# Reordering of the projection phase into one table of steps with hand-assigned PSUM banks and narrower PE waits, and separate load semaphores for the first batch group

A Trainium2 kernel in raw Bass, reviewed for correctness before it was run.

## The reference

~~~python
import numpy as np
import jax
import jax.numpy as jnp
def _softmax(x, axis=-1):
    return jax.nn.softmax(x, axis=axis)
def _gelu(x):
    return jax.nn.gelu(x, approximate=True)
def _silu(x):
    return jax.nn.silu(x)
def _sigmoid(x):
    return jax.nn.sigmoid(x)
def _layernorm(x, axis=-1, eps=1e-05):
    m = jnp.mean(x, axis=axis, keepdims=True)
    v = jnp.var(x, axis=axis, keepdims=True)
    return (x - m) / jnp.sqrt(v + eps)
def _scatter_add(tgt, idx, src, axis=0):
    return tgt.at[idx].add(src)
def _segment_sum(src, seg, n):
    return jax.ops.segment_sum(src, seg, n)
kernel_name = 'mk_xattn_seq_d1_seqx_r2_4e2fd5'
def setup_inputs(seed: int=0):
    np.random.seed(seed)
    _w = jnp.asarray
    def _rec_inputs():
        import jax
        import jax.numpy as jnp
        _rk = jax.random.key(seed)
        x = 7.22e-05 + 1 * jax.random.normal(jax.random.fold_in(_rk, 1), (32, 512, 512), jnp.float32)
        _lenS = 512 - jax.random.randint(jax.random.fold_in(_rk, 7), (32,), 0, max(1, 512 // 4) + 1, jnp.int32)
        _lenS2 = 512 - jax.random.randint(jax.random.fold_in(_rk, 8), (32,), 0, max(1, 512 // 4) + 1, jnp.int32)
        _ctx_1024P = jax.random.normal(jax.random.fold_in(_rk, 11), (32, 16, 512), jnp.float32)
        _ctx_1024c = jax.random.dirichlet(jax.random.fold_in(_rk, 511), 0.3 * jnp.ones((16,), jnp.float32), (32, 512))
        _ctx_1024t = jnp.einsum('bsk,bkd->bsd', _ctx_1024c, _ctx_1024P)
        _ctx_1024t = _ctx_1024t * jax.lax.rsqrt(jnp.mean(jnp.square(_ctx_1024t)) + 1e-12) * 0.953939
        ctx_1024 = 4.13588e-05 + 0.999923 * (_ctx_1024t + 0.3 * jax.random.normal(jax.random.fold_in(_rk, 611), (32, 512, 512), jnp.float32))
        return (x, ctx_1024)
    x, ctx_1024 = _rec_inputs()
    def _L0_xattn_setup():
        import jax, jax.numpy as jnp
        import numpy as np
        NH = 16
        key = jax.random.key(seed)
        ks = jax.random.split(key, 5)
        B, N, D = (4, 1024, 512)
        return {'tgt': jax.random.normal(ks[0], (B, N, D), dtype=jnp.float32), 'memory': jax.random.normal(ks[1], (B, N, D), dtype=jnp.float32), 'Wq': jax.random.normal(ks[2], (D, D), dtype=jnp.float32) * (1.0 / np.sqrt(D)), 'Wk': jax.random.normal(ks[3], (D, D), dtype=jnp.float32) * (1.0 / np.sqrt(D)), 'Wv': jax.random.normal(ks[4], (D, D), dtype=jnp.float32) * (1.0 / np.sqrt(D))}
    _L0_xattn_all = _L0_xattn_setup()
    _L0_xattn_in = {k: v for k, v in _L0_xattn_all.items() if k in ('Wq', 'Wk', 'Wv')}
    del _L0_xattn_all
    return {'x': x, 'ctx_1024': ctx_1024, 'L0_xattn_Wq': _L0_xattn_in['Wq'], 'L0_xattn_Wk': _L0_xattn_in['Wk'], 'L0_xattn_Wv': _L0_xattn_in['Wv']}
def reference(x, ctx_1024, L0_xattn_Wq, L0_xattn_Wk, L0_xattn_Wv):
    import jax
    import jax.numpy as jnp
    def _L0_xattn_ref(tgt, memory, Wq, Wk, Wv):
        import jax, jax.numpy as jnp
        import numpy as np
        NH = 16
        B, N, D = tgt.shape
        dk = D // NH
        scale = 1.0 / np.sqrt(dk)
        q = (tgt @ Wq.T).reshape(B, N, NH, dk).transpose(0, 2, 1, 3)
        k = (memory @ Wk.T).reshape(B, N, NH, dk).transpose(0, 2, 1, 3)
        v = (memory @ Wv.T).reshape(B, N, NH, dk).transpose(0, 2, 1, 3)
        scores = jnp.einsum('bhqd,bhkd->bhqk', q, k) * scale
        probs = jax.nn.softmax(scores, axis=-1)
        att = jnp.einsum('bhqk,bhkd->bhqd', probs, v)
        att = att.transpose(0, 2, 1, 3).reshape(B, N, D)
        tgt2 = att[0]
        return tgt + tgt2
    x = _L0_xattn_ref(x, ctx_1024, L0_xattn_Wq, L0_xattn_Wk, L0_xattn_Wv)
    return x
_drawn_inputs = setup_inputs
def setup_inputs(seed=0):
    import zlib
    import numpy as np
    out = dict(_drawn_inputs(seed))
    spreads = {}
    factors = {}
    for name, (base, spread) in spreads.items():
        noise = np.random.default_rng([zlib.crc32(name.encode()), seed]).standard_normal(out[name].shape)
        drawn = base * np.exp(spread * noise) if base else spread * noise
        out[name] = jnp.asarray(drawn.astype(out[name].dtype))
    for name, factor in factors.items():
        out[name] = (out[name] * factor).astype(out[name].dtype)
    return out
~~~

## The kernel before

This version passed the check below.

~~~python
from contextlib import ExitStack
import concourse.bass as bass
from concourse import mybir
F32 = mybir.dt.float32
F32R = mybir.dt.float32r
ALU = mybir.AluOpType
ACT = mybir.ActivationFunctionType
AX_X = mybir.AxisListType.X
P = 128
HEADS = 16
DK = 32
HPG = P // DK
BPG = 4
def cross_attention_add(nc, x, ctx, wq, wk, wv, out):
    B, N, D = x.shape
    T = N // P
    C = D // P
    HG = HEADS // HPG
    G = B // BPG
    RING = G - 1
    HALF = D // 2
    HALF_HEADS, HALF_GROUPS, HALF_TILES = HEADS // 2, HG // 2, HALF // P
    AHEAD = 3
    MAX_AHEAD = 2
    S_BANKS = AHEAD + 1
    PT_SLOTS = HPG + 2
    Q_SLOTS = 2 * HPG
    SCALE = float(DK) ** -0.5
    HI, LO = 0, 1
    PASSES = ((HI, HI), (HI, LO), (LO, HI))
    DVE_GROUPS = (0, 2, 4, 6)
    POOL_GROUPS = (1, 3, 5, 7)
    assert T == 4 and C == 4 and HG == 4 and N == 512 and D == HEADS * DK
    x_rows = x.rearrange("b (j p) d -> p j b d", p=P)
    out_rows = out.rearrange("b (j p) d -> p j b d", p=P)
    with ExitStack() as stack:
        def sb(name, shape, dtype=F32, where=stack):
            return where.enter_context(nc.sbuf_tensor(name, shape, dtype))
        def sem(name):
            return stack.enter_context(nc.semaphore(name))
        x_first = sb("x_first", [P, T, BPG, D])
        RAW_KQ, RAW_V_WQ_T, WK_T, X0_T, WV_T, CTX_T = range(RING, RING + 6)
        CTX_RAW = RING - 1
        with ExitStack() as early:
            sb("slots_before_wk_t", [P, WK_T, BPG, D], where=early)
            wk_t = sb("wk_t", [P, 2, C, HALF], F32R, where=early)
            sb("slots_before_wv_t", [P, WV_T - X0_T, BPG, D], where=early)
            wv_t = sb("wv_t", [P, 2, C, HALF], F32R, where=early)
            ctx_t = sb("ctx_t", [P, 2, C, N], F32R, where=early)
        ring = sb("ring", [P, 2 * RING, BPG, D])
        ctx_raw = ring[:, CTX_RAW, :, :]
        wk_raw, wq_raw = ring[:, RAW_KQ, 0:HALF_TILES, :], ring[:, RAW_KQ, HALF_TILES:, :]
        wv_raw = ring[:, RAW_V_WQ_T, 0:HALF_TILES, :]
        wq_t = ring[:, RAW_V_WQ_T, HALF_TILES:, :].rearrange("p a (c n) -> p (a c) n", n=HALF)
        x0_t = ring[:, X0_T, :, :]
        ident = sb("ident", [P, P])
        q_t = sb("q_t", [P, HG, N])
        q_diag = sb("q_diag", [P, 2, Q_SLOTS, P], F32R)
        k_t = sb("k_t", [P, 2, HG, N], F32R)
        v = sb("v", [P, T, D])
        probs = sb("probs", [P, 2, N])
        probs_t = sb("probs_t", [P, PT_SLOTS, T, P])
        att_t = sb("att_t", [P, HG, P])
        att = sb("att", [P, D])
        neg_max = sb("neg_max", [P, HEADS])
        row_sum = sb("row_sum", [P, HEADS])
        recip = sb("recip", [P, HEADS])
        bank = stack.enter_context(nc.psum_tensor("bank", [P, 8, 512], F32))
        PT_BANK, ATT_T_BANK, ATT_BANK = S_BANKS, S_BANKS + 2, S_BANKS + 3
        att_t_ps = bank[:, ATT_T_BANK, :].rearrange("p (g n) -> p g n", g=HG)
        att_ps = bank[:, ATT_BANK, :]
        ctx_loaded, wk_loaded, x0_loaded, wq_loaded, wv_loaded = (
            sem(n) for n in ("ctx_loaded", "wk_loaded", "x0_loaded", "wq_loaded", "wv_loaded"))
        loaded = [sem(f"loaded{g}") for g in range(G)]
        added = [sem(f"added{g}") for g in range(G)]
        stored = [sem(f"stored{g}") for g in range(G)]
        ident_ready, q_zeroed = sem("ident_ready"), sem("q_zeroed")
        bank_filled, dve_evacuated, act_evacuated = sem("bank_filled"), sem("dve_evacuated"), sem("act_evacuated")
        q_hi_ready, q_lo_ready = sem("q_hi_ready"), sem("q_lo_ready")
        scores_ready, max_ready, exp_ready = sem("scores_ready"), sem("max_ready"), sem("exp_ready")
        transposed, probs_t_ready = sem("transposed"), sem("probs_t_ready")
        att_t_summed, att_t_ready = sem("att_t_summed"), sem("att_t_ready")
        att_back, recip_ready, att_ready, att_ps_ready = (
            sem("att_back"), sem("recip_ready"), sem("att_ready"), sem("att_ps_ready"))
        jobs = []
        def job(kind, i, half, how):
            jobs.append((kind, i, half, how))
        phase_end = {}
        for half in range(2):
            for i in range(HALF_TILES):
                job("wq_t", i, half, ("dve", "act")[i % 2])
            phase_end["wq_t", half] = len(jobs)
            if half == 0:
                for c in range(C):
                    job("x0_t", c, 0, ("dve", "act")[c % 2])
            for i in range(HALF_GROUPS):
                job("queries", i, half, "act")
            phase_end["queries", half] = len(jobs)
            if half == 0:
                for c in range(C):
                    job("ctx_t", c, 0, "split")
                phase_end["ctx_t", 0] = len(jobs)
            for i in range(HALF_TILES):
                job("wk_t", i, half, "split")
            phase_end["wk_t", half] = len(jobs)
            for i in range(HALF_GROUPS):
                job("keys", i, half, "split")
            phase_end["keys", half] = len(jobs)
            for i in range(HALF_TILES):
                job("wv_t", i, half, "split")
            phase_end["wv_t", half] = len(jobs)
            for i in range(T // 2):
                job("values", i, half, "dve")
            phase_end["values", half] = len(jobs)
        first_half = range(0, phase_end["values", 0])
        job_bank = []
        for n, (kind, i, half, _) in enumerate(jobs):
            if half == 0:
                job_bank.append(PT_BANK + (n - phase_end["keys", 0]) if n >= phase_end["keys", 0] else n % 8)
            elif n < phase_end["keys", 1]:
                job_bank.append((n - first_half.stop) % ATT_T_BANK)
            else:
                job_bank.append(S_BANKS - 1 + (n - phase_end["keys", 1]) % 3)
        by_act = [how in ("split", "act") for *_, how in jobs]
        by_dve = [how in ("split", "dve") for *_, how in jobs]
        def emptied(eng, n):
            eng.wait_ge(act_evacuated, sum(by_act[:n]))
            eng.wait_ge(dve_evacuated, sum(by_dve[:n]))
        def job_dest(n):
            kind, i, half, _ = jobs[n]
            ps = bank[:, job_bank[n], :]
            two = ps.rearrange("p (a n) -> p a n", a=2)
            if kind == "ctx_t":
                return [ctx_t[:, part, i, :] for part in (HI, LO)], ps
            if kind in ("wk_t", "wv_t"):
                w = wk_t if kind == "wk_t" else wv_t
                return [w[:, part, 2 * i:2 * i + 2, :] for part in (HI, LO)], two
            if kind == "keys":
                return [k_t[:, part, half * HALF_GROUPS + i, :] for part in (HI, LO)], ps
            if kind == "x0_t":
                return [x0_t[:, i, :]], ps
            if kind == "wq_t":
                return [wq_t[:, 2 * i:2 * i + 2, :]], two
            if kind == "queries":
                return [q_t[:, half * HALF_GROUPS + i, :]], ps
            return [v[:, 2 * i:2 * i + 2, half * HALF:(half + 1) * HALF]], two
        def unit(j, half=1):
            return j + half
        def unit_cols(j, half):
            return slice(half * HALF, (half + 1) * HALF) if isinstance(j, int) and j == 0 else slice(0, D)
        def x_slot(j, g, cols=slice(0, D)):
            if g == 0:
                return x_first[:, j, :, cols]
            return ring[:, (j % 2) * RING + (g - 1), :, cols]
        def laid_out_at(first, last_head, more):
            return [h for h in range(HPG // 2, HEADS, HPG)
                    if first <= h < last_head and (h + Q_SLOTS < HEADS and first == 0 and last_head == HEADS
                                                   or h + Q_SLOTS >= HEADS and more)]
        block = stack.enter_context(nc.Block())
        @block.sync
        def _(sp):
            def load(j, g):
                if g == 0:
                    sp.dma_start(x_first[:, j, 1:BPG, :], x_rows[:, j, 1:BPG, :]).then_inc(loaded[0], 16)
                else:
                    sp.dma_start(x_slot(j, g), x_rows[:, j, g * BPG:(g + 1) * BPG, :]).then_inc(loaded[g], 16)
            def load_weights(half, w, to, loads):
                rows = w[half * HALF:(half + 1) * HALF, :]
                sp.dma_start(to, rows.rearrange("(t p) d -> p t d", p=P)).then_inc(loads, 16)
            def store(j, g, half=1):
                sp.wait_ge(added[g], unit(j, half) + 1)
                cols = unit_cols(j, half)
                sp.dma_start(out_rows[:, j, g * BPG:(g + 1) * BPG, cols], x_slot(j, g, cols)).then_inc(stored[g], 16)
            def reload(j, g):
                sp.wait_ge(stored[g], (unit(j) + 1) * 16)
                sp.wait_ge(loaded[g], (j + 2) * 16)
                load(j + 2, g)
            load_weights(0, wq, wq_raw, wq_loaded)
            sp.dma_start(x_first[:, :, 0, :], x_rows[:, :, 0, :]).then_inc(x0_loaded, 16)
            sp.dma_start(ctx_raw, ctx[0].rearrange("(t p) d -> p t d", p=P)).then_inc(ctx_loaded, 16)
            load_weights(0, wk, wk_raw, wk_loaded)
            load_weights(0, wv, wv_raw, wv_loaded)
            load(0, 0)
            for g in range(1, G):
                if g - 1 == CTX_RAW:
                    sp.wait_ge(bank_filled, phase_end["ctx_t", 0])
                load(0, g)
            sp.wait_ge(bank_filled, phase_end["wv_t", 0])
            load_weights(1, wq, wq_raw, wq_loaded)
            load_weights(1, wk, wk_raw, wk_loaded)
            load_weights(1, wv, wv_raw, wv_loaded)
            for j in range(1, T):
                sp.wait_ge(loaded[0], j * 16)
                load(j, 0)
            for g in range(G):
                store(0, g, 0)
            held_until = {RAW_KQ: phase_end["wk_t", 1], RAW_V_WQ_T: phase_end["wv_t", 1], WK_T: phase_end["keys", 1],
                          X0_T: phase_end["queries", 1]}
            for g in range(1, G):
                sp.wait_ge(bank_filled, held_until.get(RING + g - 1, len(jobs)))
                sp.wait_ge(loaded[g], 16)
                load(1, g)
            LAG = 2
            for j in range(2):
                for g in range(G):
                    store(j, g)
                    if g - LAG >= 1:
                        reload(j, g - LAG)
                for g in range(G - LAG, G):
                    reload(j, g)
            with sp.Fori(2, T) as j:
                for g in range(G):
                    store(j, g)
            for g in range(G):
                sp.wait_ge(stored[g], (unit(T - 1) + 1) * 16)
        @block.gpsimd
        def _(pool):
            nc.gpsimd.memset(ident[:, :], 0.0).then_inc(ident_ready, 1)
            pool.wait_ge(ident_ready, 1)
            nc.gpsimd.affine_select(out=ident[:, :], in_=ident[:, :], compare_op=ALU.not_equal, fill=1.0, base=0,
                                    pattern=[[-1, P]], channel_multiplier=1).then_inc(ident_ready, 1)
            nc.gpsimd.memset(q_diag[:, :, :, :].bitcast(F32), 0.0).then_inc(q_zeroed, 1)
            def add_unit(j, half=1):
                cols = unit_cols(j, half)
                pool.wait_ge(att_ready, unit(j, half) + 1)
                for g in POOL_GROUPS:
                    pool.wait_ge(loaded[g], (j + 1) * 16)
                    xs = x_slot(j, g, cols)
                    a = att[:, cols]
                    nc.gpsimd.tensor_tensor(xs, xs, a.unsqueeze(1).to_broadcast([P, BPG, a.shape[1]]),
                                            ALU.add).then_inc(added[g], 1)
            add_unit(0, 0)
            add_unit(0, 1)
            with pool.Fori(1, T) as j:
                add_unit(j)
        @block.tensor
        def _(pe):
            mm = nc.tensor.matmul
            inputs = {("ctx_t", 0): ctx_loaded, ("wk_t", 0): wk_loaded, ("x0_t", 0): x0_loaded, ("wq_t", 0): wq_loaded,
                      ("wv_t", 0): wv_loaded}
            used = {}
            def project(n):
                kind, i, half, _ = jobs[n]
                ps = bank[:, job_bank[n], :]
                if (kind, i) in inputs:
                    pe.wait_ge(inputs[kind, i], 16 * (half + 1))
                if i == 0 and kind in ("keys", "queries", "values"):
                    emptied(pe, n)
                elif job_bank[n] in used:
                    emptied(pe, used[job_bank[n]] + 1)
                used[job_bank[n]] = n
                if kind in ("ctx_t", "x0_t"):
                    raw = ctx_raw if kind == "ctx_t" else x_first[:, :, 0, :]
                    for t in range(T):
                        last = nc.tensor.transpose(ps[:, t * P:(t + 1) * P], raw[:, t, i * P:(i + 1) * P], ident[:, :])
                elif kind in ("wk_t", "wq_t", "wv_t"):
                    raw = {"wk_t": wk_raw, "wq_t": wq_raw, "wv_t": wv_raw}[kind]
                    for m in range(2 * HALF_TILES):
                        c, t = 2 * i + m // HALF_TILES, m % HALF_TILES
                        last = nc.tensor.transpose(ps[:, m * P:(m + 1) * P], raw[:, t, c * P:(c + 1) * P], ident[:, :])
                elif kind == "keys":
                    for c in range(C):
                        for a, b in PASSES:
                            last = mm(ps, wk_t[:, a, c, i * P:(i + 1) * P], ctx_t[:, b, c, :],
                                      start=(c == 0 and (a, b) == PASSES[0]), stop=(c == C - 1 and (a, b) == PASSES[-1]))
                elif kind == "queries":
                    for c in range(C):
                        last = mm(ps, wq_t[:, c, i * P:(i + 1) * P], x0_t[:, c, :], start=(c == 0), stop=(c == C - 1))
                else:
                    for m in range(2):
                        t = 2 * i + m
                        for c in range(C):
                            for a, b in PASSES:
                                last = mm(ps[:, m * HALF:(m + 1) * HALF], ctx_t[:, a, c, t * P:(t + 1) * P], wv_t[:, b, c, :],
                                          start=(c == 0 and (a, b) == PASSES[0]), stop=(c == C - 1 and (a, b) == PASSES[-1]))
                last.then_inc(bank_filled, 1)
            def scores(j, h):
                g = h // HPG
                if h % HPG == 0:
                    pe.wait_ge(q_lo_ready, j * HG + g + 1)
                for a, b in PASSES:
                    last = mm(bank[:, h % S_BANKS, :], q_diag[:, a, h % Q_SLOTS, :], k_t[:, b, g, :],
                              start=((a, b) == PASSES[0]), stop=((a, b) == PASSES[-1]))
                last.then_inc(scores_ready, 1)
            def weigh_values(j, g):
                pe.wait_ge(probs_t_ready, j * HEADS + (g + 1) * HPG)
                if not (isinstance(j, int) and j == 0 and g == 0):
                    pe.wait_ge(att_t_ready, j * HG + g)
                for t in range(T):
                    for i in range(HPG):
                        h = g * HPG + i
                        last = mm(att_t_ps[i * DK:(i + 1) * DK, g, :], v[:, t, h * DK:(h + 1) * DK],
                                  probs_t[:, h % PT_SLOTS, t, :], start=(t == 0), stop=(t == T - 1),
                                  tile_position=(0, i * DK))
                last.then_inc(att_t_summed, 1)
            def turn_back(j, groups, half=1):
                pe.wait_ge(att_t_ready, j * HG + groups.stop)
                if not (isinstance(j, int) and unit(j, half) == 0):
                    pe.wait_ge(added[DVE_GROUPS[-1]], unit(j, half))
                for g in groups:
                    last = nc.tensor.transpose(att_ps[:, g * P:(g + 1) * P], att_t[:, g, :], ident[:, :])
                last.then_inc(att_back, 1)
            def heads(j, first, last_head, more):
                for h in range(first, last_head):
                    pe.wait_ge(exp_ready, j * HEADS + h + 1)
                    for t in range(T):
                        last = nc.tensor.transpose(bank[:, PT_BANK + h % 2, t * P:(t + 1) * P],
                                                   probs[:, h % 2, t * P:(t + 1) * P], ident[:, :])
                    last.then_inc(transposed, 1)
                    if h + AHEAD < last_head:
                        scores(j, h + AHEAD)
                    elif more:
                        scores(j + 1, h + AHEAD - HEADS)
                    if h % HPG == 1 and h - HPG >= first:
                        weigh_values(j, h // HPG - 1)
                weigh_values(j, last_head // HPG - 1)
            pe.wait_ge(ident_ready, 2)
            for half in range(2):
                start = first_half.stop * half
                for n in range(start, phase_end["wv_t", half]):
                    project(n)
                    if half == 1 and n + 1 == phase_end["wq_t", 1]:
                        turn_back(0, range(0, HALF_GROUPS), 0)
                for h in range(AHEAD):
                    used.pop(h, None)
                emptied(pe, phase_end["keys", half])
                for h in range(AHEAD):
                    scores(0, half * HALF_HEADS + h)
                for n in range(phase_end["wv_t", half], phase_end["values", half]):
                    project(n)
                emptied(pe, phase_end["values", half])
                used.clear()
                heads(0, half * HALF_HEADS, (half + 1) * HALF_HEADS, half == 1)
            turn_back(0, range(HALF_GROUPS, HG), 1)
            with pe.Fori(1, T - 1) as j:
                heads(j, 0, HEADS, True)
                turn_back(j, range(HG))
            heads(T - 1, 0, HEADS, False)
            turn_back(T - 1, range(HG))
        @block.scalar
        def _(act):
            def empty(n):
                if by_act[n]:
                    act.wait_ge(bank_filled, n + 1)
                    to, ps = job_dest(n)
                    if jobs[n][0] == "queries":
                        nc.scalar.mul(to[0], ps, SCALE).then_inc(act_evacuated, 1)
                    else:
                        nc.scalar.copy(to[HI], ps).then_inc(act_evacuated, 1)
            def query_high(j, g):
                for i in range(HPG):
                    rows = slice(i * DK, (i + 1) * DK)
                    last = nc.scalar.copy(q_diag[rows, HI, (g * HPG + i) % Q_SLOTS, :], q_t[rows, g, bass.ds(j * P, P)])
                last.then_inc(q_hi_ready, 1)
            def copy_transposed(j, h):
                act.wait_ge(transposed, j * HEADS + h + 1)
                nc.scalar.copy(probs_t[:, h % PT_SLOTS, :, :],
                               bank[:, PT_BANK + h % 2, :].rearrange("p (t n) -> p t n", t=T)).then_inc(probs_t_ready, 1)
            def heads(j, first, last_head, more):
                for h in range(first, last_head):
                    act.wait_ge(max_ready, j * HEADS + h + 1)
                    nc.scalar.activation(probs[:, h % 2, :], bank[:, h % S_BANKS, :], ACT.Exp, bias=neg_max[:, h:h + 1],
                                         scale=1.0, accum_out=row_sum[:, h:h + 1]).then_inc(exp_ready, 1)
                    if h > first:
                        copy_transposed(j, h - 1)
                    if h in laid_out_at(first, last_head, more):
                        g = (h + Q_SLOTS) // HPG
                        act.wait_ge(scores_ready, j * HEADS + (g - 1) * HPG)
                        query_high(j + g // HG, g % HG)
                copy_transposed(j, last_head - 1)
            for half in range(2):
                start = first_half.stop * half
                for n in range(start, phase_end["wk_t", half]):
                    empty(n)
                if half == 0:
                    act.wait_ge(q_zeroed, 1)
                act.wait_ge(act_evacuated, sum(by_act[:phase_end["queries", half]]))
                for g in range(half * HALF_GROUPS, (half + 1) * HALF_GROUPS):
                    query_high(0, g)
                for n in range(phase_end["wk_t", half], phase_end["values", half]):
                    empty(n)
                heads(0, half * HALF_HEADS, (half + 1) * HALF_HEADS, half == 1)
            with act.Fori(1, T - 1) as j:
                heads(j, 0, HEADS, True)
            heads(T - 1, 0, HEADS, False)
        @block.vector
        def _(dve):
            def empty(n):
                if by_dve[n]:
                    to, ps = job_dest(n)
                    if jobs[n][3] == "split":
                        dve.wait_ge(act_evacuated, sum(by_act[:n + 1]))
                        nc.vector.tensor_tensor(to[LO], ps, to[HI].bitcast(F32), ALU.subtract).then_inc(dve_evacuated, 1)
                    else:
                        dve.wait_ge(bank_filled, n + 1)
                        nc.vector.tensor_copy(to[0], ps).then_inc(dve_evacuated, 1)
            def query_low(j, g):
                dve.wait_ge(q_hi_ready, j * HG + g + 1)
                for i in range(HPG):
                    rows, slot = slice(i * DK, (i + 1) * DK), (g * HPG + i) % Q_SLOTS
                    last = nc.vector.tensor_tensor(q_diag[rows, LO, slot, :], q_t[rows, g, j * P:(j + 1) * P],
                                                   q_diag[rows, HI, slot, :].bitcast(F32), ALU.subtract)
                last.then_inc(q_lo_ready, 1)
            def head_max(j, h):
                dve.wait_ge(scores_ready, j * HEADS + h + 1)
                nc.vector.tensor_reduce(neg_max[:, h:h + 1], bank[:, h % S_BANKS, :], AX_X, ALU.max,
                                        negate=True).then_inc(max_ready, 1)
            def invert_sums(j, g):
                dve.wait_ge(exp_ready, j * HEADS + (g + 1) * HPG)
                cols = slice(g * HPG, (g + 1) * HPG)
                nc.vector.reciprocal(recip[:, cols], row_sum[:, cols]).then_inc(recip_ready, 1)
            def copy_att_t(j, g):
                dve.wait_ge(att_t_summed, j * HG + g + 1)
                nc.vector.tensor_copy(att_t[:, g, :], att_t_ps[:, g, :]).then_inc(att_t_ready, 1)
            def normalize(j, half=1):
                cols = unit_cols(j, half)
                hs = slice(cols.start // DK, cols.stop // DK)
                dve.wait_ge(att_back, unit(j, half) + 1)
                dve.wait_ge(recip_ready, j * HG + hs.stop // HPG)
                if unit(j, half) > 0:
                    dve.wait_ge(added[POOL_GROUPS[-1]], unit(j, half))
                back = att_ps[:, cols].rearrange("p (h d) -> p h d", d=DK)
                inverse = recip[:, hs].unsqueeze(2).to_broadcast([P, hs.stop - hs.start, DK])
                nc.vector.tensor_tensor(att[:, cols].rearrange("p (h d) -> p h d", d=DK), back, inverse,
                                        ALU.mult).then_inc(att_ready, 1)
                nc.vector.tensor_tensor(back, back, inverse, ALU.mult).then_inc(att_ps_ready, 1)
            def add(j, g, half=1):
                cols = unit_cols(j, half)
                dve.wait_ge(att_ps_ready, unit(j, half) + 1)
                dve.wait_ge(loaded[g], (j + 1) * 16)
                xs = x_slot(j, g, cols)
                a = att_ps[:, cols]
                nc.vector.tensor_tensor(xs, xs, a.unsqueeze(1).to_broadcast([P, BPG, a.shape[1]]),
                                        ALU.add).then_inc(added[g], 1)
            def heads(j, first, last_head, more, adds):
                adds = list(adds)
                for h in range(first + MAX_AHEAD, last_head):
                    head_max(j, h)
                    if h % HPG == 2 and h - HPG >= first:
                        invert_sums(j, h // HPG - 1)
                    if h % HPG == 0 and h - 2 * HPG >= first:
                        copy_att_t(j, h // HPG - 2)
                    if h - AHEAD in laid_out_at(first, last_head, more):
                        g = (h - AHEAD + Q_SLOTS) // HPG
                        query_low(j + g // HG, g % HG)
                    if adds and h % 3 == 0:
                        add(*adds.pop(0))
                while adds:
                    add(*adds.pop(0))
                g = last_head // HPG - 1
                invert_sums(j, g)
                copy_att_t(j, g - 1)
                if more:
                    for h in range(MAX_AHEAD):
                        head_max(j + 1, h)
                    query_low(j + 1, HALF_GROUPS - 1)
                copy_att_t(j, g)
            for half in range(2):
                start = first_half.stop * half
                adds = [] if half == 0 else [(0, g, 0) for g in DVE_GROUPS]
                for n in range(start, phase_end["wk_t", half]):
                    empty(n)
                    if half == 1 and n + 1 == phase_end["wq_t", 1]:
                        normalize(0, 0)
                    if adds and n >= phase_end["wq_t", 1]:
                        add(*adds.pop(0))
                for g in range(half * HALF_GROUPS, (half + 1) * HALF_GROUPS):
                    query_low(0, g)
                for n in range(phase_end["wk_t", half], phase_end["wv_t", half]):
                    empty(n)
                for h in range(MAX_AHEAD):
                    head_max(0, half * HALF_HEADS + h)
                for n in range(phase_end["wv_t", half], phase_end["values", half]):
                    empty(n)
                heads(0, half * HALF_HEADS, (half + 1) * HALF_HEADS, half == 1, adds)
            normalize(0, 1)
            for j in range(1, T):
                heads(j, 0, HEADS, j + 1 < T, [(j - 1, g) for g in DVE_GROUPS])
                normalize(j)
            for g in DVE_GROUPS:
                add(T - 1, g)
_INS = ["x", "ctx_1024", "L0_xattn_Wq", "L0_xattn_Wk", "L0_xattn_Wv"]
def kernel(**inputs):
    import numpy as _np
    import concourse.bacc as _bacc
    from concourse import mybir as _mybir
    from concourse.bass_utils import run_bass_kernel_spmd as _run
    nc = _bacc.Bacc("TRN2", target_bir_lowering=False, num_devices=1)
    arrays, args = {}, []
    for name in _INS:
        a = _np.ascontiguousarray(inputs[name])
        arrays[f"in_{name}_dram"] = a
        args.append(nc.dram_tensor(f"in_{name}_dram", a.shape, _mybir.dt.from_np(a.dtype), kind="ExternalInput").ap())
    shape = arrays["in_x_dram"].shape
    out = nc.dram_tensor("out_0_dram", shape, _mybir.dt.float32, kind="ExternalOutput").ap()
    cross_attention_add(nc, *args, out)
    r = _run(nc, [arrays], core_ids=[0])
    return r.results[0]["out_0_dram"]
~~~

## The change

The rework replaces the nested loops that built the projection jobs with two step lists, `STEPS` and `BANKS`, which PE, ACT and DVE all walk in the same order. Projections are interleaved so that a matmul job waits only for the jobs it reads (`NEEDS`) and for its bank's last user, instead of for every earlier evacuation. The first scores start while the second `keys` job of the half is still to run, and the four half-width adds are spread between the second half's jobs. The four `x_first` loads each get their own semaphore, so they can be issued early without waiting on one another.

~~~diff
--- before.py
+++ after.py
@@ -70,9 +70,10 @@
         att_t_ps = bank[:, ATT_T_BANK, :].rearrange("p (g n) -> p g n", g=HG)
         att_ps = bank[:, ATT_BANK, :]
         ctx_loaded, wk_loaded, x0_loaded, wq_loaded, wv_loaded = (
             sem(n) for n in ("ctx_loaded", "wk_loaded", "x0_loaded", "wq_loaded", "wv_loaded"))
-        loaded = [sem(f"loaded{g}") for g in range(G)]
+        first_loaded = [sem(f"first_loaded{j}") for j in range(T)]
+        loaded = [None] + [sem(f"loaded{g}") for g in range(1, G)]
         added = [sem(f"added{g}") for g in range(G)]
         stored = [sem(f"stored{g}") for g in range(G)]
         ident_ready, q_zeroed = sem("ident_ready"), sem("q_zeroed")
         bank_filled, dve_evacuated, act_evacuated = sem("bank_filled"), sem("dve_evacuated"), sem("act_evacuated")
@@ -81,47 +82,33 @@
         transposed, probs_t_ready = sem("transposed"), sem("probs_t_ready")
         att_t_summed, att_t_ready = sem("att_t_summed"), sem("att_t_ready")
         att_back, recip_ready, att_ready, att_ps_ready = (
             sem("att_back"), sem("recip_ready"), sem("att_ready"), sem("att_ps_ready"))
-        jobs = []
-        def job(kind, i, half, how):
-            jobs.append((kind, i, half, how))
-        phase_end = {}
+        STEPS = (
+            ["wq_t"] * HALF_TILES + ["x0_t"] * C + ["ctx_t"] * C + ["queries"] + ["wk_t"] * HALF_TILES
+            + ["queries", "lay out queries", "keys"] + ["wv_t"] * HALF_TILES + ["first scores", "keys"]
+            + ["values"] * (T // 2),
+            ["wq_t"] * HALF_TILES + ["wk_t"] * HALF_TILES + ["finish first half", "add", "queries", "add"]
+            + ["wv_t"] * HALF_TILES + ["queries", "lay out queries", "add", "keys", "first scores", "keys", "add"]
+            + ["values"] * (T // 2))
+        BANKS = ([0, 1] + [2, 3, 4, 5] + [6, 7, 0, 1] + [2] + [3, 4] + [5, 6] + [7, 4] + [5] + [6, 7],
+                 [0, 1] + [2, 3] + [4] + [5, 0] + [1, 3] + [4] + [5, 3])
+        EVACUATION = {"ctx_t": ["split"], "wk_t": ["split"], "wv_t": ["split"], "keys": ["split"], "x0_t": ["dve", "act"],
+                      "wq_t": ["dve", "act"], "queries": ["act"], "values": ["dve"]}
+        jobs, job_bank, steps, last_job = [], [], [], {}
         for half in range(2):
-            for i in range(HALF_TILES):
-                job("wq_t", i, half, ("dve", "act")[i % 2])
-            phase_end["wq_t", half] = len(jobs)
-            if half == 0:
-                for c in range(C):
-                    job("x0_t", c, 0, ("dve", "act")[c % 2])
-            for i in range(HALF_GROUPS):
-                job("queries", i, half, "act")
-            phase_end["queries", half] = len(jobs)
-            if half == 0:
-                for c in range(C):
-                    job("ctx_t", c, 0, "split")
-                phase_end["ctx_t", 0] = len(jobs)
-            for i in range(HALF_TILES):
-                job("wk_t", i, half, "split")
-            phase_end["wk_t", half] = len(jobs)
-            for i in range(HALF_GROUPS):
-                job("keys", i, half, "split")
-            phase_end["keys", half] = len(jobs)
-            for i in range(HALF_TILES):
-                job("wv_t", i, half, "split")
-            phase_end["wv_t", half] = len(jobs)
-            for i in range(T // 2):
-                job("values", i, half, "dve")
-            phase_end["values", half] = len(jobs)
-        first_half = range(0, phase_end["values", 0])
-        job_bank = []
-        for n, (kind, i, half, _) in enumerate(jobs):
-            if half == 0:
-                job_bank.append(PT_BANK + (n - phase_end["keys", 0]) if n >= phase_end["keys", 0] else n % 8)
-            elif n < phase_end["keys", 1]:
-                job_bank.append((n - first_half.stop) % ATT_T_BANK)
-            else:
-                job_bank.append(S_BANKS - 1 + (n - phase_end["keys", 1]) % 3)
+            banks, count = iter(BANKS[half]), {}
+            for what in STEPS[half]:
+                if what in EVACUATION:
+                    i = count[what] = count.get(what, -1) + 1
+                    steps.append((half, len(jobs)))
+                    jobs.append((what, i, half, EVACUATION[what][i % len(EVACUATION[what])]))
+                    job_bank.append(next(banks))
+                    last_job[what, half] = len(jobs)
+                else:
+                    steps.append((half, what))
+        last_job["ctx_t", 1], last_job["x0_t", 1] = last_job["ctx_t", 0], last_job["x0_t", 0]
+        NEEDS = {"keys": ("ctx_t", "wk_t"), "queries": ("x0_t", "wq_t"), "values": ("ctx_t", "wv_t")}
         by_act = [how in ("split", "act") for *_, how in jobs]
         by_dve = [how in ("split", "dve") for *_, how in jobs]
         def emptied(eng, n):
             eng.wait_ge(act_evacuated, sum(by_act[:n]))
@@ -160,9 +147,9 @@
         @block.sync
         def _(sp):
             def load(j, g):
                 if g == 0:
-                    sp.dma_start(x_first[:, j, 1:BPG, :], x_rows[:, j, 1:BPG, :]).then_inc(loaded[0], 16)
+                    sp.dma_start(x_first[:, j, 1:BPG, :], x_rows[:, j, 1:BPG, :]).then_inc(first_loaded[j], 16)
                 else:
                     sp.dma_start(x_slot(j, g), x_rows[:, j, g * BPG:(g + 1) * BPG, :]).then_inc(loaded[g], 16)
             def load_weights(half, w, to, loads):
                 rows = w[half * HALF:(half + 1) * HALF, :]
@@ -182,21 +169,20 @@
             load_weights(0, wv, wv_raw, wv_loaded)
             load(0, 0)
             for g in range(1, G):
                 if g - 1 == CTX_RAW:
-                    sp.wait_ge(bank_filled, phase_end["ctx_t", 0])
+                    sp.wait_ge(bank_filled, last_job["ctx_t", 0])
                 load(0, g)
-            sp.wait_ge(bank_filled, phase_end["wv_t", 0])
+            for j in range(1, T):
+                load(j, 0)
+            sp.wait_ge(bank_filled, last_job["wv_t", 0])
             load_weights(1, wq, wq_raw, wq_loaded)
             load_weights(1, wk, wk_raw, wk_loaded)
             load_weights(1, wv, wv_raw, wv_loaded)
-            for j in range(1, T):
-                sp.wait_ge(loaded[0], j * 16)
-                load(j, 0)
             for g in range(G):
                 store(0, g, 0)
-            held_until = {RAW_KQ: phase_end["wk_t", 1], RAW_V_WQ_T: phase_end["wv_t", 1], WK_T: phase_end["keys", 1],
-                          X0_T: phase_end["queries", 1]}
+            held_until = {RAW_KQ: last_job["wk_t", 1], RAW_V_WQ_T: last_job["queries", 1], WK_T: last_job["keys", 1],
+                          X0_T: last_job["queries", 1]}
             for g in range(1, G):
                 sp.wait_ge(bank_filled, held_until.get(RING + g - 1, len(jobs)))
                 sp.wait_ge(loaded[g], 16)
                 load(1, g)
@@ -243,13 +229,12 @@
                 kind, i, half, _ = jobs[n]
                 ps = bank[:, job_bank[n], :]
                 if (kind, i) in inputs:
                     pe.wait_ge(inputs[kind, i], 16 * (half + 1))
-                if i == 0 and kind in ("keys", "queries", "values"):
-                    emptied(pe, n)
-                elif job_bank[n] in used:
-                    emptied(pe, used[job_bank[n]] + 1)
-                used[job_bank[n]] = n
+                before = max([used.get(job_bank[n], 0)] + [last_job[k, half] for k in NEEDS.get(kind, ())])
+                if before:
+                    emptied(pe, before)
+                used[job_bank[n]] = n + 1
                 if kind in ("ctx_t", "x0_t"):
                     raw = ctx_raw if kind == "ctx_t" else x_first[:, :, 0, :]
                     for t in range(T):
                         last = nc.tensor.transpose(ps[:, t * P:(t + 1) * P], raw[:, t, i * P:(i + 1) * P], ident[:, :])
@@ -314,24 +299,21 @@
                     if h % HPG == 1 and h - HPG >= first:
                         weigh_values(j, h // HPG - 1)
                 weigh_values(j, last_head // HPG - 1)
             pe.wait_ge(ident_ready, 2)
-            for half in range(2):
-                start = first_half.stop * half
-                for n in range(start, phase_end["wv_t", half]):
-                    project(n)
-                    if half == 1 and n + 1 == phase_end["wq_t", 1]:
-                        turn_back(0, range(0, HALF_GROUPS), 0)
-                for h in range(AHEAD):
-                    used.pop(h, None)
-                emptied(pe, phase_end["keys", half])
-                for h in range(AHEAD):
-                    scores(0, half * HALF_HEADS + h)
-                for n in range(phase_end["wv_t", half], phase_end["values", half]):
-                    project(n)
-                emptied(pe, phase_end["values", half])
-                used.clear()
-                heads(0, half * HALF_HEADS, (half + 1) * HALF_HEADS, half == 1)
+            for half, what in steps:
+                if what == "finish first half":
+                    turn_back(0, range(0, HALF_GROUPS), 0)
+                elif what == "first scores":
+                    emptied(pe, last_job["keys", half] - 1)
+                    for h in range(AHEAD):
+                        scores(0, half * HALF_HEADS + h)
+                elif isinstance(what, int):
+                    project(what)
+                    if what + 1 == last_job["values", half]:
+                        emptied(pe, what + 1)
+                        used.clear()
+                        heads(0, half * HALF_HEADS, (half + 1) * HALF_HEADS, half == 1)
             turn_back(0, range(HALF_GROUPS, HG), 1)
             with pe.Fori(1, T - 1) as j:
                 heads(j, 0, HEADS, True)
                 turn_back(j, range(HG))
@@ -367,20 +349,19 @@
                         g = (h + Q_SLOTS) // HPG
                         act.wait_ge(scores_ready, j * HEADS + (g - 1) * HPG)
                         query_high(j + g // HG, g % HG)
                 copy_transposed(j, last_head - 1)
-            for half in range(2):
-                start = first_half.stop * half
-                for n in range(start, phase_end["wk_t", half]):
-                    empty(n)
-                if half == 0:
-                    act.wait_ge(q_zeroed, 1)
-                act.wait_ge(act_evacuated, sum(by_act[:phase_end["queries", half]]))
-                for g in range(half * HALF_GROUPS, (half + 1) * HALF_GROUPS):
-                    query_high(0, g)
-                for n in range(phase_end["wk_t", half], phase_end["values", half]):
-                    empty(n)
-                heads(0, half * HALF_HEADS, (half + 1) * HALF_HEADS, half == 1)
+            for half, what in steps:
+                if what == "lay out queries":
+                    if half == 0:
+                        act.wait_ge(q_zeroed, 1)
+                    act.wait_ge(act_evacuated, sum(by_act[:last_job["queries", half]]))
+                    for g in range(half * HALF_GROUPS, (half + 1) * HALF_GROUPS):
+                        query_high(0, g)
+                elif isinstance(what, int):
+                    empty(what)
+                    if what + 1 == last_job["values", half]:
+                        heads(0, half * HALF_HEADS, (half + 1) * HALF_HEADS, half == 1)
             with act.Fori(1, T - 1) as j:
                 heads(j, 0, HEADS, True)
             heads(T - 1, 0, HEADS, False)
         @block.vector
@@ -426,9 +407,12 @@
                 nc.vector.tensor_tensor(back, back, inverse, ALU.mult).then_inc(att_ps_ready, 1)
             def add(j, g, half=1):
                 cols = unit_cols(j, half)
                 dve.wait_ge(att_ps_ready, unit(j, half) + 1)
-                dve.wait_ge(loaded[g], (j + 1) * 16)
+                if g == 0:
+                    dve.wait_ge(first_loaded[j], 16)
+                else:
+                    dve.wait_ge(loaded[g], (j + 1) * 16)
                 xs = x_slot(j, g, cols)
                 a = att_ps[:, cols]
                 nc.vector.tensor_tensor(xs, xs, a.unsqueeze(1).to_broadcast([P, BPG, a.shape[1]]),
                                         ALU.add).then_inc(added[g], 1)
@@ -454,26 +438,24 @@
                     for h in range(MAX_AHEAD):
                         head_max(j + 1, h)
                     query_low(j + 1, HALF_GROUPS - 1)
                 copy_att_t(j, g)
-            for half in range(2):
-                start = first_half.stop * half
-                adds = [] if half == 0 else [(0, g, 0) for g in DVE_GROUPS]
-                for n in range(start, phase_end["wk_t", half]):
-                    empty(n)
-                    if half == 1 and n + 1 == phase_end["wq_t", 1]:
-                        normalize(0, 0)
-                    if adds and n >= phase_end["wq_t", 1]:
-                        add(*adds.pop(0))
-                for g in range(half * HALF_GROUPS, (half + 1) * HALF_GROUPS):
-                    query_low(0, g)
-                for n in range(phase_end["wk_t", half], phase_end["wv_t", half]):
-                    empty(n)
-                for h in range(MAX_AHEAD):
-                    head_max(0, half * HALF_HEADS + h)
-                for n in range(phase_end["wv_t", half], phase_end["values", half]):
-                    empty(n)
-                heads(0, half * HALF_HEADS, (half + 1) * HALF_HEADS, half == 1, adds)
+            adds = [(0, g, 0) for g in DVE_GROUPS]
+            for half, what in steps:
+                if what == "finish first half":
+                    normalize(0, 0)
+                elif what == "add":
+                    add(*adds.pop(0))
+                elif what == "lay out queries":
+                    for g in range(half * HALF_GROUPS, (half + 1) * HALF_GROUPS):
+                        query_low(0, g)
+                elif what == "first scores":
+                    for h in range(MAX_AHEAD):
+                        head_max(0, half * HALF_HEADS + h)
+                elif isinstance(what, int):
+                    empty(what)
+                    if what + 1 == last_job["values", half]:
+                        heads(0, half * HALF_HEADS, (half + 1) * HALF_HEADS, half == 1, adds if half == 1 else [])
             normalize(0, 1)
             for j in range(1, T):
                 heads(j, 0, HEADS, j + 1 < T, [(j - 1, g) for g in DVE_GROUPS])
                 normalize(j)
~~~

## The check

The check is the build for the chip, then a run in the instruction-level simulator with its race detector on. The run must end, and the outputs must be finite and agree with the reference within bounds. The ways it can end:

A. it passes
B. a data race: two accesses to the same memory (SBUF, PSUM or DRAM) that nothing orders, a PSUM bank conflict among them
C. a semaphore race: a wait that different increments can meet, or an increment or clear that is not ordered with a wait and can change what the wait sees
D. deadlock or hang: instructions wait on each other for ever, whether the build finds the cycle, the simulator stops, or the run times out
E. NaN or inf turns up in an output or on the way
F. wrong values: finite, but they differ from the reference by more than the check allows
G. a read of memory that was never written or still holds another tile's data, or an access out of bounds
H. the build refuses the kernel: no space, an operand or instruction that the hardware rules do not allow, or a check of the builder such as low-precision accumulation
I. the chip stops the program with an error

## The review, before the run

**Job numbering.** Half 0 holds jobs 0–19: wq 0–1, x0 2–5, ctx 6–9, queries 10 and 13, wk 11–12, keys 14 and 17, wv 15–16, values 18–19. Half 1 holds 20–31: wq 20–21, wk 22–23, queries 24 and 27, wv 25–26, keys 28–29, values 30–31. `BANKS` has 20 and 12 entries, so `next(banks)` never runs out.

**PSUM bank reuse (highest risk).** `used` stores n+1, and `emptied(pe, before)` covers every job below that.
- Half 0: job 8 (bank 0) waits for 1, job 16 (bank 4) for 13, job 17 (bank 5) for 14. Jobs 18 and 19 wait for 17, which covers jobs 14 and 15 in banks 6 and 7.
- Half 1 starts with `used` cleared. Banks 0–3 are free because PE waited for `exp_ready` 8. Banks 4–5 are free because `weigh_values(0, 1)` waited for `probs_t_ready` 8.
- Later in half 1: job 26 (bank 0) waits for 21, 28 (bank 3) for 24, 29 (bank 4) for 25, 30 for 27, 31 (bank 3) for 29.
- Banks 6 and 7 are untouched by half-1 jobs, so the half-0 attention in bank 7 survives for the adds.

**First scores (least trusted).** `emptied(pe, last_job["keys", half] - 1)` waits for jobs 0–16, then for jobs 0–28. Heads 0–2 and 8–10 need only key groups 0 and 2, which are jobs 14 and 28. The last users of banks 0–2 are jobs 8, 9, 10 in half 0 and 26, 27, 22 in half 1, all covered. Heads of the second key group are scored only inside `heads`, after `emptied(pe, what + 1)`.

**Operands of the narrower waits.** Queries wait for x0_t and wq_t (6, then 22), keys for wk_t (13, then 24), values for wv_t (17, then 27). The half-1 entries for ctx_t and x0_t point at their half-0 jobs. Rewrites of `wq_t`, `wk_t` and `wv_t` in half 1 follow `bank_filled` of later PE work than their half-0 readers.

**Ring slots.** Slot 8 holds `wv_raw` and `wq_t`. Its release moved to `last_job["queries", 1]` = 28, after both wv_t jobs and both queries. Slot 7 is released at 24, slot 9 at 30, slot 10 at 28, and slots 11–13 at 32. Half-1 weights load at `bank_filled` 17, after every raw half-0 read. `ctx_raw` is released at 10.

**Load semaphores.** Each `first_loaded[j]` receives one DMA's 16, and `add` waits for 16, so no other increment can meet that wait. `loaded[0]` is None: `reload`, the second `load` loop and Pool all use g ≥ 1, and DVE branches on `g == 0` with a Python integer j. The `x_first` rows are disjoint and alias nothing, so early loads need no wait.

**Deadlock.** DVE finishes jobs 15 and 16 before `head_max(0, 0)`, and job 28 before `head_max(0, 8)`, so PE's waits at the first scores can be met. `query_low` waits for ACT, which has its own queries evacuations to wait for and, in half 0, `q_zeroed`, which Pool raises after its memset. DVE reaches `normalize(0, 0)` after jobs 22–23, whose PE work precedes `turn_back`. SP issues all j = 0 loads and the half-1 weights before any store wait. There are four "add" steps for four DVE groups, so the list is empty at half-1 `heads`, and `added[6]` reaches 1 before `turn_back(0, ..., 1)` needs it.

**q_diag.** Half-1 layout reuses slots 0–7. ACT has passed `max_ready` 8, so scores 0–7 are done. `q_lo_ready` 3 and 4 guard heads 8 and 12.

**Own-engine waits.** ACT waits for `sum(by_act[:14])` and `sum(by_act[:28])`, exactly what it has issued by then.

**Shapes and numerics.** `i` restarts in each half, so the destinations in `q_t`, `k_t` and `v` are the earlier ones. Arithmetic and split passes are unchanged. No use of `phase_end` or `first_half` remains, and only three semaphores are added.

Every suspicion closes on a wait. The remaining risk is an ordering that the relaxed waits no longer supply by accident.

A 0.88, B 0.05, C 0.01, D 0.02, E 0.005, F 0.015, G 0.01, H 0.01, I 0.00

Forecast: A.

## The result

The version passed the check.

## An earlier try

An earlier version of this change deadlocked:

~~~text
DeadlockException: Deadlock detected!
simulate(): machine quiescent with 54 timeline(s) still parked — deadlock:
  core 0 I-1436: parked on DeviceAcquire { device: Engine { engine: Activation, component: WAIT_STAGE }, role: OTHER, parts: DeviceParts { mask: 65535, mode: 0 } }
  core 0 I-1436: parked on SemWait { wait: SyncWait { sync_type: semaphore, id: 140, ant_name: Some("max_ready"), wait_mode: sem_ge_imm, wait_value: Some(5), wait_reg: None }, receive_overhead_ns: 8 }
  core 0 I-1438: parked on DeviceAcquire { device: Engine { engine: Activation, component: WAIT_STAGE }, role: OTHER, parts: DeviceParts { mask: 65535, mode: 0 } }
  core 0 I-1440: parked on DeviceAcquire { device: Engine { engine: Activation, component: WAIT_STAGE }, role: OTHER, parts: DeviceParts { mask: 65535, mode: 0 } }
  core 0 I-1442: parked on DeviceAcquire { device: Engine { engine: Activation, component: WAIT_STAGE }, role: OTHER, parts: DeviceParts { mask: 65535, mode: 0 } }
  core 0 I-1444: parked on DeviceAcquire { device: Engine { engine: Activation, component: WAIT_STAGE }, role: OTHER, parts: DeviceParts { mask: 65535, mode: 0 } }
[cut]
~~~

From that version to this one:

~~~diff
--- before.py
+++ after.py
@@ -454,7 +454,7 @@
                 elif isinstance(what, int):
                     empty(what)
                     if what + 1 == last_job["values", half]:
-                        heads(0, half * HALF_HEADS, (half + 1) * HALF_HEADS, half == 1, adds)
+                        heads(0, half * HALF_HEADS, (half + 1) * HALF_HEADS, half == 1, adds if half == 1 else [])
             normalize(0, 1)
             for j in range(1, T):
                 heads(j, 0, HEADS, j + 1 < T, [(j - 1, g) for g in DVE_GROUPS])
~~~

## Why

**The earlier try decides one place.** It differed only in the last argument of DVE's `heads` call, where it passed `adds` in both halves.

- In half 0 that list held four adds. `heads(0, 0, 8, False, adds)` starts at h = 2, and `if adds and h % 3 == 0` first fires at h = 3, after `head_max(0, 3)`.
- That `add(0, 0, 0)` waits for `att_ps_ready` to reach `unit(j, half) + 1` = 1. Only `normalize` increments it.
- In DVE's program the first `normalize(0, 0)` belongs to the step "finish first half" of half 1. That is later than half-0 `heads`, so the waiter comes first, its holder comes after it in the same stream, and neither runs.
- The numbers fit the tool text. The first scores give `max_ready` 2, and h = 2 and h = 3 make it 4. ACT at h = 4 waits for `max_ready` 5, the parked wait that is printed.
- The passing version gives half 0 an empty list. In half 1 the four "add" steps have already popped all four adds.

**First scores.** `emptied(pe, last_job["keys", half] - 1)` waits for jobs 0–16, then jobs 0–28. Heads 0–2 need key group 0 (job 14), and heads 8–10 need group 2 (job 28). Banks 0–2 were last used by jobs 8, 9, 10 and then 26, 27, 22. Without the `- 1`, PE would wait for the evacuation of job 17, which it projects only after this step, and would hang (not run). Heads of the second key group are scored only after `emptied(pe, what + 1)`.

**Narrower operand waits.** `before` is the larger of the bank's last user and the last jobs in `NEEDS`. Values wait for wv_t (17, then 27), keys for wk_t (13, then 24), and queries for x0_t and wq_t (6, then 22). Leaving "wk_t" out of `NEEDS` would let job 14 wait only for jobs 0–9, through ctx_t, and read `wk_t` before jobs 11 and 12 are evacuated (not run). The "wv_t" entry adds nothing in this order: PE's first scores have already waited for jobs 15 and 16, then 25 and 26.

**Bank reuse.** `used[job_bank[n]] = n + 1` stores the count that `emptied` needs. Storing n would leave the bank's last evacuation out of the wait. Half 1 starts with `used` cleared. That is safe because PE has waited for `exp_ready` 8 (banks 0–3) and `probs_t_ready` 8 (banks 4–5).

**Ring slot 8.** It holds `wv_raw` and `wq_t`. The new order puts the last half-1 queries job (27) after the wv_t jobs (25, 26), and the release moved with it to `last_job["queries", 1]` = 28. The old key would name 27, one job short of the last reader. In this code SP reaches that wait only after `store(0, 6, 0)` has waited for `added[6]`, which DVE raises after emptying job 29, so the stores would have covered the old key too (not run).

**Load semaphores.** The old code serialised the `x_first` loads with `sp.wait_ge(loaded[0], j * 16)`. The new code drops that wait but gives each load its own `first_loaded[j]`, so only one DMA can meet each wait of 16. The Trainium skill's DMA page says that two DMAs in flight on one semaphore can fill each other's count. Dropping the wait and keeping one semaphore would have let several loads be in flight on one semaphore (not run).

**Not settled.** One pass shows that the set of waits suffices for this run. It does not show that each wait is needed. The deadlock listing is cut before any DVE line, so DVE's place in it comes from counting the code.

## On a chip

Nothing shown ran on a chip. The Trainium skill's PSUM page says that two engines on one bank and quadrant at once raise an error and can corrupt data, reads against reads included; the code keeps ACT and DVE apart on split jobs with `dve.wait_ge(act_evacuated, sum(by_act[:n + 1]))`, and hardware timing of the reordered jobs is untested. Whether the chip rounds the F32R high and low parts as the simulator does also rests on nothing shown.

## The review in hindsight

The forecast was right. It was decided by numbering all 32 jobs and checking the bank waits of jobs 8, 16–19, 26 and 28–31 against the jobs that last used those banks, with the first scores worked out for both halves. The slot-8 release at 28 was also checked against the new order.

There is one real gap, in the deadlock paragraph. It says "There are four "add" steps for four DVE groups, so the list is empty at half-1 `heads`", and says nothing of the list at half-0 `heads`. The list is now built once, before the steps, so it is full at half-0 `heads`. Only `adds if half == 1 else []` keeps those adds from waiting on a `normalize` that DVE issues later. The review never quotes that line, and it is where the earlier try hung. Walking DVE's half-0 `heads` to h = 3 would have shown how much rests on it.

## What to carry to other kernels

When nested loops become one list of steps, look for state that used to be rebuilt on each pass and is now built once, and follow it through the first pass as well as the last. For each wait, find the increments it needs and check that none of them stands later in the waiter's own stream. When jobs are reordered, work out again which job is the last reader of each reused buffer and move the release with it. When a wait between DMAs is dropped, give each DMA in flight its own semaphore, or wait for their total.
